# A change to a kernel

A Trainium2 kernel in raw Bass. Each change is traced through the code before it is run; then its result is given, and at the end why.

## The inputs

From the reference program:

~~~python
kernel_name = 'mk_xattn_ffn_d2_seqx_r4_72fc23'
~~~

The reference program's inputs, by name, type and shape:

~~~text
x: float32 [4, 512, 256]
ctx_1024: float32 [4, 512, 256]
L0_xattn_Wq: float32 [256, 256]
L0_xattn_bq: float32 [256]
L0_xattn_Wk: float32 [256, 256]
L0_xattn_bk: float32 [256]
L0_xattn_Wv: float32 [256, 256]
L0_xattn_bv: float32 [256]
L0_xattn_Wo: float32 [256, 256]
L0_xattn_bo: float32 [256]
L0_ffn_W_up: float32 [1024, 256]
L0_ffn_W_down: float32 [256, 1024]
L0_ffn_W_q: float32 [512, 256]
L0_ffn_keys: float32 [4, 64, 2, 64]
L0_ffn_down_embed: float32 [1024, 256]
L0_ffn_up_embed: float32 [1024, 256]
L1_xattn_Wq: float32 [256, 256]
L1_xattn_Wk: float32 [256, 256]
L1_xattn_Wv: float32 [256, 256]
L1_ffn_ln_gamma: float32 [256]
L1_ffn_ln_beta: float32 [256]
L1_ffn_gate_w: float32 [8, 256]
L1_ffn_w1: float32 [8, 512, 256]
L1_ffn_w2: float32 [8, 256, 512]
~~~

## The kernel

This version passes the check below. Parts that the changes do not touch are left out, as marked.

~~~python
from collections import Counter, namedtuple
from contextlib import ExitStack
import numpy as np
import concourse.bass as bass
from concourse import mybir
ALU = mybir.AluOpType
ACT = mybir.ActivationFunctionType
AX = mybir.AxisListType.X
F32 = mybir.dt.float32
F32R = mybir.dt.float32r
F16 = mybir.dt.float16
U32 = mybir.dt.uint32
P = 128
B, T, D = 4, 512, 256
TT, KC = T // P, D // P
H, DH = 16, 16
HG = 4
NG = H // HG
NU = NG * TT
# ... lines 20 to 27 left out
LASTU = B * NU
# ... lines 29 to 51 left out
XW = D + ME + 2
# ... lines 53 to 75 left out
    low = np.stack([(i % HALF) // DH == part for part in (1, 2)], 1).astype(np.float32)
    e = np.arange(ME)
    tab = np.zeros((P, NTAB), np.float32)
    def put(name, value):
        at, n = TAB[name]
        tab[:, at:at + n] = value
    put("expert", e)
    put("upto", (e[None, :] <= e[:-1, None]).reshape(-1))
    put("tile", np.arange(NTILE))
    put("row", i[:, None])
    put("base", CAP * e)
    put("token", P * np.arange(B * TT)[None, :] + i[:, None])
    return {
        "c_tab": tab, "c_before": (i[:, None] < i[None, :]).astype(np.float16),
        "c_ident": np.eye(P, dtype=np.float32),
        "c_dist": np.abs(i[:, None] - i[None, :]).astype(np.float32),
        "c_rows": rows, "c_low": low,
        "c_sel": sel.reshape(2 * NK, -1),
    }
Job = namedtuple("Job", "n kind b i by done bank after")
EMPTIED_BY_ACT = ("xt", "v", "on", "gt", "wr", "gb", "ns")
PREPARE = {-22: ("xt", 0), -21: ("xt", 1), -20: ("k", 0), -17: ("k", 1), -16: ("q", 0), -15: ("q", 1), -13: ("v", 0), -12: ("v", 1)}
PREPARE_SECOND = {-17: ("xt", 0), -16: ("xt", 1), -15: ("k", 0), -14: ("k", 1), -13: ("q", 0), -12: ("q", 1), -11: ("v", 0), -10: ("v", 1)}
FINISH = {21: ("on", 0), 22: ("on", 1), 23: ("wo", 0), 24: ("wo", 1)}
ROUTE = {25: ("gt", 0), 26: ("gt", 1), 27: ("gl", 0), 31: ("rk", 0)}
FIRST = (("xt", 0), ("xt", 1), ("k", 0), ("k", 1), ("q", 0))
START = {-3: ("q", 1), 8: ("wr", 0), 9: ("wr", 1), 13: ("gb", 0)}
MORE = {0: 6, 1: 6, 2: 6, 3: 5, 4: 5, 5: 5, 6: 5, 7: 5, 8: 5}
# ... lines 104 to 110 stand in the diff
STACKS = (None, 10, 12, 12)
NEXT_CTX = ((2, -9), (-LEAD, -9))
def attention_jobs():
    n, count, table, at, turn, last = 0, {"a": 0, "d": 0}, [], {}, Counter(), {}
    for L in range(2):
        steps = {}
        def add(U, kind, b, i):
            nonlocal n
            by = "a" if kind in EMPTIED_BY_ACT else "d"
            count[by] += 1
            banks = AHEAD if L == 0 and U != "first" and U < 0 else EARLY if L and U < 0 else JBANK
            bank = banks[turn[banks] % len(banks)]
            turn[banks] += 1
            job = Job(n, kind, b, i, by, count[by], bank, last.get(bank))
            at[L, kind, b, i] = last[bank] = job
            steps.setdefault(U, []).append(job)
            n += 1
        steps["first"] = []
        scored = 0
        for kind, i in FIRST if L == 0 else ():
            add("first", kind, 0, i)
        for U in STEPS[L]:
            steps.setdefault(U, [])
            extra = []
            for b in range(B):
                prepare = PREPARED[L][b]
                if b and U - NU * b in prepare:
                    extra.append((prepare[U - NU * b][0], b, prepare[U - NU * b][1]))
# ... lines 139 to 146 left out
            scores = [("s", n // (4 * NU), n % (4 * NU)) for n in range(scored, min(scored + more, 4 * LASTU))]
# ... lines 148 to 150 left out
            if U >= 6 and U % 4 == 2 and U - 6 < LASTU:
# ... lines 152 to 158 left out
            if U % 4 == 1 and L == 0 and 1 < U < LASTU - 3 or U % 4 == 1 and L and 0 <= U + 3 < LASTU:
# ... lines 160 to 162 left out
def front_order():
    order = []
    for s in range(NTL + 3):
# ... lines 166 to 169 left out
        if s % 2 and (s + 3) // 2 < NTL // 2:
            order.append(("xt", (s + 3) // 2, 0))
# ... lines 172 to 186 left out
class Own:
    def __init__(self, eng, sem):
        self.eng, self.sem, self.k = eng, sem, 0
    def __call__(self, ins):
        ins.then_inc(self.sem, 1)
        self.k += 1
    def wait(self):
        self.eng.wait_ge(self.sem, self.k)
def build(nc, a, out):
    ctx = ExitStack()
    with ctx:
        sb = lambda name, shape, dt=F32: ctx.enter_context(nc.sbuf_tensor(name, shape, dt))
        sem = lambda name: ctx.enter_context(nc.semaphore(name))
# ... lines 200 to 221 left out
        x_tok = sb("x_tok", [P, B, TT, D])
        on = sb("on", [P, TT, D])
# ... lines 224 to 244 left out
        eb = lambda name, shape, dt=F32: early.enter_context(nc.sbuf_tensor(name, shape, dt))
# ... lines 246 to 252 left out
        xn = eb("xn", [P, TT, D])
# ... lines 254 to 272 left out
        pay = sb("pay", [P, 2, TT, XW])
        xnT3 = sb("xnT3", [P, KC, T])
        mv3 = sb("mv3", [P, TT, 2])
        vv = sb("vv", [P, 2, TT])
        rs3 = sb("rs3", [P, 2, TT])
        lg = sb("lg", [P, TT, ME])
# ... lines 279 to 284 left out
        gz3 = sb("gz3", [P, TT])
# ... lines 286 to 318 left out
        xnb_first = [xn[:, 2 * p:2 * p + 2, :] for p in range(2)]
# ... lines 320 to 329 left out
        accT = xn[:].rearrange("p t d -> p (t d)")
        ffh = [on[:].rearrange("p t d -> p (t d)"), wff1[:, 1]]
        half_of = lambda buf, i: buf[:, 4 * i:4 * i + 4, :].rearrange("p a t -> p (a t)")
        ff1s = [half_of(sq, i).rearrange("p (k n) -> p k n", k=KC) for i in range(2)]
        downs = [half_of(sk, i).rearrange("p (k n) -> p k n", k=KC) for i in range(2)]
        wst_hl = [wst[:, i].rearrange("p (w i n) -> p w i n", w=2, i=2) for i in range(2)]
        raw = [moe_w[:, i].rearrange("p (w n) -> p w n", w=2) for i in range(2)]
        col = lambda name: tab[:, TAB[name][0]:sum(TAB[name])]
        st_rows = pt[:, 0:2, :]
        st_dist = pt[:, 3, 0:P]
        st_wq = wst[0:RD, 1, 0:8 * D].bitcast(F32).rearrange("p (a d) -> p a d", d=D)
        st_keys = wst[0:RD, 1, 8 * D:8 * D + RH * 2 * NK].bitcast(F32)
        wret_full = wst[:, 1, 2560:2560 + KC * RH * 2 * NK].rearrange("p (k n) -> p k n", k=KC).bitcast(F32)
        bo_full = wk[1][:, 0, :]
        bv_wide = last_up[:].rearrange("p (k m) -> p k m", k=KC)
        wfirst = wst[:, 0, 0:4 * KC * P].bitcast(F32).rearrange("p (w k e n) -> p w k e n", w=2, k=KC, e=2)
        bfirst = wst[:, 0, 3072:3080].bitcast(F32).rearrange("p (w i e) -> p w i e", w=2, i=2)
        low_rows = wst[:, 0, 3080:3082].bitcast(F32)
        first_high = wst[:, 0, 1024:1024 + 4 * T].rearrange("p (n t) -> p n t", n=4)
        st_sel = wst[:, 0, 0:2 * NX * YK].bitcast(F32)
        ps = ctx.enter_context(nc.psum_tensor("ps", [P, 8, 512], F32))
        table, at, jobs, emptied = attention_jobs()
        front = {item: n for n, item in enumerate(front_order())}
        order6 = front_order()
        pairs = {item: n for n, item in enumerate(ring_order())}
        order4 = ring_order()
        pair_of = lambda item: ps[:, 2 + 2 * (pairs[item] % 2):4 + 2 * (pairs[item] % 2), :].rearrange("p a t -> p (a t)")
        s_x = [sem(f"x_in{b}") for b in range(B)]
        s_ctx = [sem(f"ctx_in{i}") for i in range(2)]
        s_wk = sem("key_weights_in"); s_wqk = sem("query_weights_in"); s_w = sem("weights_in"); s_late = sem("late_weights_in"); s_ci = sem("consts_in")
        s_selin = sem("selector_in"); s_sel = sem("selector_ready")
# ... lines 361 to 367 stand in the diff
        s_st = sem("scoresT_psum"); s_e = sem("probs_ready")
        s_pv = sem("pv_psum"); s_near = sem("near_bias_applied"); s_nr = sem("near_bias_ready"); s_oT = sem("o_copied"); s_xb = sem("x_plus_bo"); s_res = sem("residual_added")
        s_n1 = sem("ln1_out"); s_wh = sem("weights_hi"); s_wl = sem("down_weights_split"); s_wl2 = sem("up_weights_split")
        s_front = sem("front_psum"); s_fe = sem("front_emptied"); s_xsl = sem("x_split")
        s_top = sem("top8_ready"); s_small = sem("top8_exp"); s_rz = sem("top8_sum"); s_cl = sem("clamped_pairs"); s_wc = sem("clamped_weight")
        s_tl = sem("sim_lo")
        s_S = sem("logit_psum"); s_pe = sem("p_exp"); s_pm = sem("p_masked")
        s_hd = sem("hd_psum"); s_u = sem("u_ready"); s_w4 = sem("expert_weights"); s_sum = sem("heads_added"); s_pown = sem("pool_own")
        s_f = sem("ff_psum"); s_fs = sem("ff_silu"); s_pre = sem("first_rows_low"); s_fd = sem("ff_down"); s_yu = sem("y_up"); s_x2 = sem("x2_ready")
        s_bh = sem("first_tiles_high"); s_cn = sem("first_norm_out"); s_v2 = sem("ln2_seed"); s_r2 = sem("ln2_rstd")
        s_zero = sem("expert_rows_zeroed"); s_tab = sem("tables_in");
        s_raw = [sem(f"raw_weights_in{i}") for i in range(2)]
        s_wsp = sem("expert_weights_split"); s_wxo = [sem(f"expert_weights_out{i}") for i in range(2)]; s_wx = [sem(f"expert_in{e}") for e in range(ME)]
        s_seed = sem("ln3_seed"); s_rs3 = sem("ln3_rstd"); s_ln3 = sem("ln3_out")
        s_gm = sem("gate_shifted"); s_ge = sem("gate_exp"); s_pick = sem("experts_picked")
        s_row = sem("sim_rows_ready"); s_rows = sem("expert_rows_known"); s_sent = [sem(f"rows_sent{i}") for i in range(2)]
        s_tile = sem("tile_tables"); s_xr = [sem(f"tile_in{i}") for i in range(3)]
        s_t1 = sem("tile_turned"); s_xh = sem("tile_hi"); s_xl = sem("tile_split")
        s_up = sem("up_psum"); s_gelu = sem("gelu_ready"); s_t2 = sem("gelu_turned")
        s_gh = sem("gelu_hi"); s_gl = sem("gelu_split"); s_dn = sem("down_psum")
        s_meta = sem("tile_rows_out"); s_y = sem("y_scaled"); s_yo = [sem(f"y_sent{i}") for i in range(3)]
        s_yin = [sem(f"y_in{i}") for i in range(4)]; s_fin = sem("out_ready")
        s_o = sem("out_stored")
        s_own = sem("dve_own")
        NQK, NW, NLATE, NCI = 2, 6, 9, 2
        x_split = lambda p: (s_jd, at[0, "nx", 0, p].done) if p < 2 else (s_xsl, p - 1)
        t_split = lambda n: (s_jd, at[0, "nt", 0, n].done) if n < 2 else (s_tl, n - 1)
        kcut = lambda w: w.rearrange("(k p) n -> p k n", p=P)
# ... lines 396 to 399 left out
        def _(sp):
# ... lines 401 to 410 left out
            def write_rows(L, b, kind, s):
# ... lines 412 to 414 left out
                else:
                    sp.wait_ge(s_jd, at[L, kind, b, s].done)
                dst = rows[L, b, j].rearrange("l p t -> p l t")
                alone, both = (0, slice(1, 3)) if kind == "k" else (2, slice(0, 2))
# ... lines 419 to 421 left out
            def load_stacks(L, b, g):
                if b:
                    sp.wait_ge(s_st, 2 * (LASTU * L + NU * (b - 1) + 4 * g + 3) + 2)
# ... lines 425 to 432 left out
            def load_max(L, b, g):
                n = NG * (B * L + b) + g
                sp.wait_ge(s_jd, at[L, "m", b, g].done)
# ... lines 436 to 438 left out
            def first_rows():
# ... lines 440 to 447 left out
                for g in range(NG):
# ... lines 449 to 454 left out
                for g in range(NG):
# ... lines 456 to 470 left out
            sp.dma_start(x_tok[:, 0], tokens(a["x"][0])).then_inc(s_x[0], 16)
# ... lines 472 to 479 left out
            for b in range(1, B):
                sp.dma_start(x_tok[:, b], tokens(a["x"][b])).then_inc(s_x[b], 16)
# ... lines 482 to 497 left out
            for g in range(2, NG):
# ... lines 499 to 512 left out
            sp.wait_ge(s_st, 4 * LASTU)
            sp.wait_ge(s_pv, 2 * LASTU)
# ... lines 515 to 517 left out
            for i in range(2):
                sp.wait_ge(s_sent[i], 16 * 2 * TT * 2)
# ... lines 520 to 531 left out
            for b in range(B):
                sp.wait_ge(s_fin, b + 1)
                sp.dma_start(tokens(out[b]), x_tok[:, b]).then_inc(s_o, 16)
            sp.wait_ge(s_o, 16 * B)
        @block.gpsimd
        def _(pool):
# ... lines 538 to 560 left out
            def wret_low(k):
                pool.wait_ge(s_ja, at[0, "wr", 0, k].done)
                pool.tensor_tensor(wret[:, 1, k, :], wret_full[:, k, :], wret[:, 0, k, :].bitcast(F32), ALU.subtract).then_inc(s_wrl, 1)
            def bias_out():
                pool.wait_ge(s_ja, at[0, "gb", 0, 0].done)
                pool.tensor_tensor(bo_bc[:], bo_full, bo_bc[:], ALU.add).then_inc(s_bo_bc, 1)
            def norm(L, b, blocks=range(TT)):
# ... lines 568 to 571 left out
                else:
                    pool.wait_ge(s_job, at[L, "xt", b - 1, 1].n + 1)
                for t in blocks:
                    pool.tensor_scalar(xn[:, t, :], x_tok[:, b, t, :], mv[:, b, t, 0:1], rstd[:, b, t:t + 1],
                                       ALU.subtract, ALU.mult).then_inc(s_ln, 1)
            def add_bo(b):
                if b == 0:
                    pool.wait_ge(s_bo_bc, 1)
                    pool.wait_ge(s_ln0, TT)
                else:
                    pool.wait_ge(s_ln, TT * b)
                pool.tensor_tensor(x_tok[:, b], x_tok[:, b], bo_bc[:].unsqueeze(1).broadcast_to([P, TT, D]), ALU.add).then_inc(s_xb, 1)
            pool.wait_ge(s_rows_in, 32)
            pool.wait_ge(s_conv, 3)
            for pairs_of in (slice(2, 4), slice(4, NPAIR)):
# ... lines 587 to 589 left out
            def rstd_newton():
                dst = rstd[:, 1:B, :].rearrange("p b t -> p (b t)")
                var, half = root[:, 0, TT:B * TT], root[:, 1, TT:B * TT]
                pool.wait_ge(s_lnv, 2)
# ... lines 594 to 612 left out
            def split_low(e, i2):
                i = e % 2
                pool.wait_ge(s_wsp, 3 * e + 1)
                pool.tensor_tensor(wst_hl[i][:, i2, 1], raw[i][:, i2], wst_hl[i][:, i2, 0].bitcast(F32), ALU.subtract).then_inc(s_wsp, 1)
# ... lines 617 to 642 left out
            for U in range(LASTU):
# ... lines 644 to 676 left out
            pool.tensor_tensor(ff1s[1], wff1[:], ff1s[0].bitcast(F32), ALU.subtract).then_inc(s_wl2, 1)
# ... lines 678 to 711 left out
                    add_heads(s - 2)
                if s < NTL:
                    clamped_pairs(s)
                if s in (10, 13):
                    rstd2_newton(s // 13, s // 13 + 1)
            def load_expert(e, i):
                n = EW // 4
                at_e = (ME - 1 - e) * EW
                pool.dma_start(wexp[:, at_e + i * n:at_e + (i + 1) * n].bitcast(F32), wx[e, :, i * n:(i + 1) * n]).then_inc(s_wx[e], 16)
            def ln3_newton(b):
                half = root[:, 0, 0:2 * TT]
                pool.wait_ge(s_seed, b + 1)
                for i in range(NEWTON):
                    own(pool.tensor_tensor(half, flat(rs3), flat(rs3), ALU.mult))
                    own.wait()
                    own(pool.tensor_tensor(half, half, flat(vv), ALU.mult))
                    own.wait()
                    own(pool.tensor_scalar(half, half, -0.5, 1.5, ALU.mult, ALU.add))
                    own.wait()
                    own(pool.tensor_tensor(flat(rs3), flat(rs3), half, ALU.mult))
                    own.wait()
                pool.sem_inc(s_rs3, 1)
            def norm3(b):
                pool.wait_ge(s_rs3, b + 1)
                if b >= 2:
                    pool.wait_ge(s_sent[b % 2], 16 * 2 * TT)
                for t in range(TT):
# ... lines 739 to 744 stand in the diff
                    for s in range(2):
                        pool.indirect_dma_start(xg, bass.IndirectOffsetOnAxis(ap=rowi[:, b, s, t:t + 1], axis=0), pay[:, b % 2, t, :], None,
# ... lines 747 to 753 stand in the diff
                    pool.tensor_tensor(x_tok[:, b, :, cols], x_tok[:, b, :, cols], on[:, :, cols], ALU.add).then_inc(s_res, 1)
                if U == 2:
                    rstd2_newton(2, 4)
                if U in (7, 23):
                    norm(1, 2 + (U - 7) // NU)
                b, part = divmod(U - 21, NU)
                if 0 <= b < B - 1 and part == 0:
                    ln3_newton(b)
                    norm3(b)
                b, part = divmod(U - 33, NU)
# ... lines 764 to 769 stand in the diff
                        pool.wait_ge(s_rowin, 16 * 2)
                    load_expert((U - 11) // 8, (U - 11) // 2 % 4)
                if U in range(41, 57, 2):
                    if U == 41:
                        pool.wait_ge(s_job, at[1, "v", B - 1, 1].n + 1)
                        pool.wait_ge(s_dw, rows_out(2 * B))
                    load_expert(2 + (U - 41) // 8, (U - 41) // 2 % 4)
            for j in range(NTILE):
                if j == 0:
                    pool.wait_ge(s_tile, 1)
                pool.wait_ge(s_meta, j + 1)
                pool.wait_ge(s_y, j + 1)
                pool.indirect_dma_start(yg, bass.IndirectOffsetOnAxis(ap=dest[:, j:j + 1], axis=0), yo[:, j % 3, :], None,
                                        bounds_check=2 * NTOK - 1, oob_is_err=False).then_inc(s_yo[j % 3], 16)
        @block.scalar
        def _(act):
            for dst, src in ((wk[0][:], kcut(a["wk0"])), (bqk[:, 1, :], a["bk"])):
                act.dma_start(dst, src).then_inc(s_wk, 16)
            for dst, src in ((wq[0][:], kcut(a["wq0"])), (bqk[:, 0, :], a["bq"]), (wv[0][:], kcut(a["wv0"]))):
                act.dma_start(dst, src).then_inc(s_wqk, 16)
            def empty(L, job):
                act.wait_ge(s_job, job.n + 1)
                src = ps[:, job.bank, :]
                if job.kind == "xt":
                    act.copy(xnT[:, job.i, :], src).then_inc(s_ja, 1)
                if job.kind == "on":
                    if L == 0 and job.b == B - 1 and job.i == 0:
                        act.wait_ge(s_top, 2)
# ... lines 798 to 806 left out
                if job.kind == "gt":
# ... lines 808 to 835 left out
            def attention(L):
# ... lines 837 to 845 left out
                for U in STEPS[L]:
                    Ug = LASTU * L + U
# ... lines 848 to 852 left out
                    if U >= 5 and U % 4 == 1 and U - 5 < LASTU:
# ... lines 854 to 865 left out
                    if L == 1 and U >= 30 and U % NU == 14 and U < 30 + LASTU:
                        act.wait_ge(s_gm, (U - 30) // NU + 1)
                        act.activation(ee[:], lg2[:], ACT.Exp).then_inc(s_ge, 1)
                    for half in range(2):
                        if 0 <= U < LASTU:
# ... lines 871 to 875 left out
                        if half == 0:
                            for job in table[L][U]:
                                if job.kind in ("xt", "k", "q", "v", "on", "gt", "wr", "gb", "nx", "ns", "nt"):
# ... lines 879 to 889 left out
            def first_query_rows(s):
                act.wait_ge(s_jd, at[0, "q", 0, s].done)
# ... lines 892 to 895 left out
            act.wait_ge(s_lnv, 1)
            act.activation(sd[:], mv[:, 0, :, 1], ACT.Sqrt, bias=eps[:]).then_inc(s_lnd, 1)
# ... lines 898 to 905 left out
            def x_high(p):
# ... lines 907 to 909 left out
                front_copy(xst[p % 4][:, 0].rearrange("p k t -> p (k t)"), ("xt", p, 0))
# ... lines 911 to 1021 left out
                    act.wait_ge(s_yo[j % 3], 16 * (j // 3))
                act.activation(yo[:, j % 3, :], ps[:, 6 + j % 2, 0:D], ACT.Copy, scale=wsel[:, j:j + 1]).then_inc(s_y, 1)
            act.wait_ge(s_tile, 1)
            tile_hi(0)
            for j in range(NTILE):
                gelu(j)
                if j + 1 < NTILE:
                    tile_hi(j + 1)
                if j >= 1:
                    scale(j - 1)
                gelu_hi(j)
            scale(NTILE - 1)
        @block.tensor
        def _(pe):
            def emptied_by(job):
                pe.wait_ge({"a": s_ja, "d": s_jd}[job.by], job.done)
            def bank_free(job):
                if job.after:
                    emptied_by(job.after)
            def last_ahead(L, bank):
                return max(job for U in STEPS[L] if U < 0 for job in table[L][U] if job.bank == bank)
            def products(dst, lhs, rhs, first, last):
                for i, j in ((0, 0), (0, 1), (1, 0)):
                    ins = pe.matmul(dst, lhs(i), rhs(j), start=(first and i == j == 0), stop=(last and i == 1))
                return ins
            def extra(L, job, part):
                b, i = job.b, job.i
                dst = ps[:, job.bank, :]
# ... lines 1050 to 1063 stand in the diff
                    pe.wait_ge(s_ja, at[1, "gt", b, 1].done)
                    for t in range(TT):
                        for k in range(KC):
                            ins = pe.matmul(dst[:, t * (ME + 1):(t + 1) * (ME + 1)], xnT3[:, k, t * P:(t + 1) * P], gw[:, k, :],
                                            start=(k == 0), stop=(k == KC - 1))
                    ins.then_inc(s_job, 1)
                if job.kind == "wr" and part == 0:
                    pe.wait_ge(s_wr, 16 * 2)
                    for h in range(RH):
                        for half in range(2):
                            p = 1 - half
                            ins = pe.matmul(dst[:, (2 * h + half) * NK:(2 * h + half + 1) * NK], st_wq[:, RH * p + h, i * P:(i + 1) * P],
                                            st_keys[:, (2 * h + p) * NK:(2 * h + p + 1) * NK], start=True, stop=True)
                    ins.then_inc(s_job, 1)
                if job.kind == "gb" and part == 0:
                    pe.wait_ge(s_gi, 1)
                    for k in range(KC):
                        ins = pe.matmul(dst[:, 0:D], bv_wide[:, k, :], wo[:, k, :], start=(k == 0), stop=(k == KC - 1))
                    for g, src in enumerate((gw[:, :, 0:ME], gwb[:])):
                        for k in range(KC):
                            ins = pe.matmul(dst[:, D + g * ME:D + (g + 1) * ME], ones[:], src[:, k, :], start=(k == 0), stop=(k == KC - 1))
                    ins.then_inc(s_job, 1)
                if job.kind == "nx" and part == 0:
                    pe.wait_ge(s_n1, 2 * i + 2)
                    for k in range(KC):
                        for t in range(2):
                            ins = pe.transpose(dst[:, (2 * k + t) * P:(2 * k + t + 1) * P], xnb_first[i][:, t, k * P:(k + 1) * P], ident[:])
                    ins.then_inc(s_job, 1)
                if job.kind == "ns" and part == 0:
                    pe.wait_ge(s_wrl, KC)
                    pe.wait_ge(s_jd, at[0, "nx", 0, 0].done)
# ... lines 1095 to 1097 left out
                if job.kind == "nt" and part == 0:
                    pe.wait_ge(s_ja, at[0, "ns", 0, i].done)
# ... lines 1100 to 1109 left out
                if job.kind in "kq":
# ... lines 1111 to 1113 left out
                    if part == 0 and job.kind == "q":
                        pe.wait_ge(s_ja, at[L, "xt", b, 1].done)
# ... lines 1116 to 1118 left out
                if job.kind in ("v", "wo"):
                    w, src = (wv[L], ctxT[:, b % 2]) if job.kind == "v" else (wo, xnT)
                    if job.kind == "wo" and part == 0:
                        pe.wait_ge(s_ja, at[L, "on", b, 1].done)
# ... lines 1123 to 1127 left out
            def score(L, job):
# ... lines 1129 to 1136 left out
                r = slice(HALF * s, HALF * s + MROW[L])
                pe.matmul(ps[:, job.bank, :], sq[r, pair, t * P:(t + 1) * P], sk[r, pair, :], start=True, stop=True).then_inc(s_job, 1)
            def scores_by_key(L, U, half):
                b, u = divmod(U, NU)
                g, c = divmod(u, TT)
                n = NG * (B * L + b) + g
                if c == 0 and half == 0:
                    pe.wait_ge(s_mr[n % 2], 32 * (n // 2 + 1))
                if U:
                    pe.wait_ge(s_e, 2 * (LASTU * L + U - 1) + half + 1)
                pair = 2 * g + half
                for s in range(2):
                    r = slice(HALF * s, HALF * s + MROW[L] + 1)
                    ins = pe.matmul(ps[:, 2 + 2 * half + s, :], sk[r, pair, c * P:(c + 1) * P], sq[r, pair, :], start=True, stop=True)
                ins.then_inc(s_st, 1)
            def values(L, U):
                b, u = divmod(U, NU)
                g, c = divmod(u, TT)
                Ug = LASTU * L + U
# ... lines 1156 to 1159 left out
                if u == 0 and (b or L == 0):
                    pe.wait_ge(s_ja, at[L, "v", b, 1].done)
# ... lines 1162 to 1169 left out
            def turn_out(L, job):
                bank_free(job)
                pe.wait_ge(s_oT, NG * (B * L + job.b) + job.i + 1)
# ... lines 1173 to 1178 left out
            def turn_max(L, job):
                bank_free(job)
                pe.wait_ge(s_jd, at[L, "s", job.b, 16 * job.i + 15].done)
                n = NG * (B * L + job.b) + job.i
# ... lines 1183 to 1189 left out
            def attention(L):
# ... lines 1191 to 1202 left out
                for job in table[L]["first"]:
                    if job.kind == "k" and job.i == 1:
                        pe.wait_ge(s_conv, 2)
                        pe.wait_ge(s_wqk, 16 * 3)
                        pe.wait_ge(s_ja, at[0, "xt", 0, 1].done)
# ... lines 1208 to 1212 left out
                for U in STEPS[L]:
# ... lines 1214 to 1218 left out
                    if L and U in BUSY:
                        keep_busy(BUSY[U])
# ... lines 1221 to 1226 left out
                    extras = [job for job in jobs if job not in around and job.kind in ("xt", "k", "q", "v", "on", "wo", "gt", "gl", "rk", "wr", "gb", "nx", "ns", "nt")]
                    keys = 0 <= U < LASTU
# ... lines 1229 to 1244 left out
                    if 1 <= U <= LASTU:
# ... lines 1246 to 1254 left out
            def front_free(item):
                n = front[item]
                if n:
                    pe.wait_ge(s_fe, n)
                    kind, m, _ = order6[n - 1]
                    if kind == "xt":
# ... lines 1261 to 1271 left out
            def turn_norm(p):
                front_free(("xt", p, 0))
# ... lines 1274 to 1278 left out
            def similarity(n):
                front_free(("sim", n, 0))
                pe.wait_ge(*x_split(n // 2))
                tok = slice((n % 2) * P, (n % 2 + 1) * P)
# ... lines 1283 to 1291 left out
            def hidden(n):
# ... lines 1293 to 1296 left out
                tok = slice((n % 2) * P, (n % 2 + 1) * P)
# ... lines 1298 to 1346 left out
            pe.wait_ge(s_jd, at[0, "wo", B - 1, 1].done)
# ... lines 1348 to 1472 left out
        def _(dve):
            own = Own(dve, s_own)
            def own_wait(ins):
                own(ins)
                own.wait()
# ... lines 1478 to 1502 left out
            def empty(L, job):
# ... lines 1504 to 1506 left out
                if job.kind == "s":
                    v, r = divmod(i, 4)
                    n = NG * (B * L + b) + v // 4
                    col = 8 * (r % 2) + 4 * (v // 2 % 2) + 2 * (v % 2) + r // 2
                    dve.tensor_reduce(negmax[:, n % 2, col:col + 1], src, AX, ALU.max, negate=True).then_inc(s_jd, 1)
                if job.kind in ("k", "q"):
                    which = int(job.kind == "k")
                    j = 2 * which + i
                    dve.wait_ge(s_hi, 4 * (B * L + b - L) + {"k": 0, "q": 2}[job.kind] + i + 1)
                    dve.scalar_tensor_tensor(out=hl[:, j, 1], in0=src, scalar=0.0 if L else bqk[:, which, i:i + 1], in1=hl[:, j, 0].bitcast(F32),
                                             op0=ALU.max if L else ALU.add, op1=ALU.subtract).then_inc(s_jd, 1)
                if job.kind == "nx":
                    dve.wait_ge(s_bh, i + 1)
                    dve.tensor_tensor(xst[i][:, 1].rearrange("p k t -> p (k t)"), src,
                                      xst[i][:, 0].rearrange("p k t -> p (k t)").bitcast(F32), ALU.subtract).then_inc(s_jd, 1)
                if job.kind == "nt":
                    dve.wait_ge(s_bh, 2 + i + 1)
                    dve.tensor_tensor(turned[i][:, 1], src, turned[i][:, 0].bitcast(F32), ALU.subtract).then_inc(s_jd, 1)
                if job.kind == "m":
                    n = NG * (B * L + b) + i
                    if n >= 2:
                        dve.wait_ge(s_mr[n % 2], 32 * (n // 2))
                    dve.tensor_copy(m_sb[:, n % 2, :], src[0:HG * TT, 0:P]).then_inc(s_jd, 1)
                if job.kind == "ot":
                    o4 = src.rearrange("p (t j c) -> p t j c", t=TT, j=HG)
                    if b or i:
                        dve.wait_ge(s_jd, at[L, "ot", (NG * b + i - 1) // NG, (i - 1) % NG].done)
                    own(dve.reciprocal(rec[:], o4[:, :, :, DH]))
                    own.wait()
                    if L == 1 and b:
# ... lines 1537 to 1542 stand in the diff
                    place_tokens(job, src)
                if job.kind == "wo":
                    if i == 0:
                        dve.wait_ge(s_xb, b + 1)
                    dst = x_tok[:, b, 2 * i:2 * i + 2, :].rearrange("p t d -> p (t d)")
                    dve.tensor_tensor(dst, src, dst, ALU.add).then_inc(s_jd, 1)
            def attention(L):
                if L == 0:
                    batch_stats(1)
                    first_pairs("k")
                    batch_stats(2)
                for job in table[L]["first"]:
                    if job.kind == "k" and job.i == 1:
                        first_pairs("q")
                    if job.by == "d":
                        empty(L, job)
                for U in STEPS[L]:
                    if L and U == -2:
                        add_pair(NTL // 2 - 1)
                    for job in table[L][U]:
                        if job.by == "d":
                            empty(L, job)
                    if L and U == 1:
                        rstd2_seed(2, 4)
                    if L == 0 and U == -1:
                        batch_stats(3)
                        root_seed(rstd[:, 1:B, :].rearrange("p b t -> p (b t)"), mv[:, 1:B, :, 1], root[:, 0, TT:B * TT]).then_inc(s_lnv, 1)
                    b, part = divmod(U - 26, NU)
                    if L == 0 and 0 <= b < 3 and part in (0, 1):
                        if part == 0:
                            dve.wait_ge(s_jd, at[0, "wo", b, 1].done)
                        stats(TT * b, x_tok[:, b], range(2 * part, 2 * part + 2))
# ... lines 1575 to 1585 left out
                    if L == 1 and 0 <= b < B:
                        if part in (0, 1):
                            dve.wait_ge(s_res, NG * (b + 1))
                            stats(0, x_tok[:, b], range(2 * part, 2 * part + 2))
# ... lines 1590 to 1603 left out
            def first_pairs(kind):
# ... lines 1605 to 1609 left out
                for e in range(2):
                    n = 2 * (1 - which) + e
                    dve.wait_ge(s_fpl, n + 1)
                    for s in range(2):
                        r = slice(HALF * s, HALF * s + BROW)
                        dve.scalar_tensor_tensor(out=(sk if which else sq)[r, e, :], in0=ps[r, 2 + n, :], scalar=bfirst[r, which, 0, e:e + 1],
                                                 in1=first_high[r, n, :].bitcast(F32), op0=ALU.add, op1=ALU.subtract).then_inc(s_fp, 1)
            def norm1_first(p):
                dve.wait_ge(s_job, at[0, "xt", B - 1, 1].n + 1)
                dve.wait_ge(s_jd, at[0, "wo", 0, 1].done)
                for t in range(2 * p, 2 * p + 2):
                    dve.tensor_scalar(xnb_first[p][:, t % 2, :], x_tok[:, 0, t, :], mv1[:, t, 0:1], rstd1[:, t:t + 1], ALU.subtract, ALU.mult).then_inc(s_n1, 1)
            def top8(n):
# ... lines 1623 to 1625 left out
                dve.wait_ge(*(s_ja, at[0, "ns", 0, n].done) if n < 2 else (s_fe, front["sim", n, 0] + 1))
# ... lines 1627 to 1641 left out
                own(dve.tensor_tensor(ex[:, r, 0:2 * RH, :], both, both[:, :, 0:1].broadcast_to([P, 2 * RH, 8]), ALU.subtract))
# ... lines 1643 to 1647 left out
                own(dve.tensor_tensor(ex[:, r, 2 * RH:3 * RH, :], v8[:, r], v8[:, r, :, 0:1].broadcast_to([P, RH, 8]), ALU.subtract))
                own.wait()
                dve.sem_inc(s_top, 1)
            def first_weights(which):
                w = (wq, wk)[which][0]
                for k in range(KC):
                    for e in range(2):
                        own(dve.tensor_copy(wfirst[:, which, k, e, :].rearrange("p (s i c) -> p s i c", s=2, i=4),
                                            w[:, k, :].rearrange("p (s c e) -> p s c e", s=2, e=NPAIR)[:, :, :, e].unsqueeze(2).broadcast_to([P, 2, 4, DH])))
                own.wait()
            def batch_stats(b):
                dve.wait_ge(s_x[b], 16)
                stats(TT * b, x_tok[:, b], range(TT))
                moments(TT * b, mv[:, b])
            def first_norm():
                dve.wait_ge(s_rstd, 1)
                for t in range(TT):
                    dve.tensor_scalar(xn[:, t, :], x_tok[:, 0, t, :], mv[:, 0, t, 0:1], rstd[:, 0, t:t + 1],
                                      ALU.subtract, ALU.mult).then_inc(s_ln0, 1)
            def ln3_variance(b):
                if b:
                    dve.wait_ge(s_ln3, TT * b)
                moments(0, mv3)
                own(dve.tensor_copy(vv[:, 0, :], mv3[:, :, 1]))
                own_wait(dve.tensor_scalar(gz3[:], mv3[:, :, 1], EPS, None, ALU.add))
            def ln3_root(b):
                own_wait(dve.reciprocal(gz3[:], gz3[:]))
                own_wait(dve.tensor_tensor(vv[:, 1, :], mv3[:, :, 1], gz3[:], ALU.mult))
                if b < B - 1:
# ... lines 1677 to 1697 stand in the diff
                for t in range(TT):
                    own(dve.max(mx8[:, t, :], lg[:, t, :]))
                own.wait()
                dve.tensor_tensor(lg2[:], lg[:], mx8[:, :, 0:1].broadcast_to([P, TT, ME]), ALU.subtract).then_inc(s_gm, 1)
            def gate_index(b):
                for t in range(TT):
                    own(dve.max_index(mi8[:, t, :], mx8[:, t, :], lg[:, t, :]))
                own.wait()
                own(dve.tensor_copy(two_e[:], mi8[:, :, 0:2].rearrange("p t i -> p i t")))
            def gate_pick(b):
# ... lines 1708 to 1713 stand in the diff
                dve.tensor_tensor(pick16[:], pick[:, 0], pick[:, 1], ALU.add).then_inc(s_pick, 1)
            def gate_weights(b):
                dve.wait_ge(s_ge, b + 1)
                own_wait(dve.tensor_reduce(gz[:], ee[:], AX, ALU.add))
                own(dve.reciprocal(gz[:], gz[:]))
                dve.wait_ge(s_pick, b + 1)
                own_wait(dve.tensor_tensor(ee[:], ee[:], pick16[:], ALU.mult))
                own(dve.tensor_tensor(pay[:, b % 2, :, D:D + ME], ee[:], per_t(gz[:]), ALU.mult))
            def place_tokens(job, src):
                b = job.b
                src = src[:, 0:(TT + 1) * ME].rearrange("p (t e) -> p t e", e=ME)
                count = col("base") if b == 0 else base[:]
                own_wait(dve.tensor_tensor(place[:], src[:, 0:TT], count.unsqueeze(1).broadcast_to([P, TT, ME]), ALU.add))
                dve.tensor_tensor(base[:], src[:, TT], count, ALU.add).then_inc(s_jd, 1)
            def place_rows(b):
                own_wait(dve.tensor_tensor(pick_row[:], pick[:], place[:].unsqueeze(1).broadcast_to([P, 2, TT, ME]), ALU.mult))
                own_wait(dve.tensor_reduce(rowf[:], pick_row[:], AX, ALU.add))
                own_wait(dve.tensor_copy(rowi[:, b], rowf[:]))
                dve.sem_inc(s_rows, 1)
            def tile_tables():
                per_tile = lambda v, n: v.unsqueeze(1).broadcast_to([P, NTILE, n])
                per_e = lambda v, n: v.unsqueeze(2).broadcast_to([P, NTILE, n])
                dve.wait_ge(s_jd, at[1, "rk", B - 1, 0].done)
                own_wait(dve.tensor_tensor(cnt[:], base[:], col("base"), ALU.subtract))
                own_wait(dve.tensor_scalar(cnti[:], cnt[:], float(P - 1), None, ALU.add))
                own_wait(dve.tensor_scalar(cnti[:], cnti[:], 7, None, ALU.logical_shift_right))
                own_wait(dve.tensor_copy(tiles[:], cnti[:]))
# ... lines 1741 to 1748 left out
                own_wait(dve.tensor_tensor(tile_s[:], col("tile"), tile_s[:], ALU.subtract))
# ... lines 1750 to 1759 left out
            stats(0, x_tok[:, 0], range(TT))
            moments(0, mv[:, 0])
            dve.sem_inc(s_lnv, 1)
# ... lines 1763 to 1765 left out
            dve.wait_ge(s_lnd, 1)
            dve.reciprocal(rstd[:, 0, :], sd[:]).then_inc(s_rstd, 1)
# ... lines 1768 to 1776 left out
            def norm1(p):
                if p > 2:
                    dve.wait_ge(s_front, front["xt", p - 1, 0] + 1)
                for i in range(2):
                    n = 2 * p + i
                    dve.tensor_scalar(xnb[:, i, :], x_tok[:, n // TT, n % TT, :], mv1[:, n, 0:1], rstd1[:, n:n + 1], ALU.subtract, ALU.mult).then_inc(s_n1, 1)
            def x_low(p):
                dve.wait_ge(s_fe, front["xt", p, 0] + 1)
                dve.tensor_tensor(xst[p % 4][:, 1].rearrange("p k t -> p (k t)"), ps[:, FRONT, :],
                                  xst[p % 4][:, 0].rearrange("p k t -> p (k t)").bitcast(F32), ALU.subtract).then_inc(s_xsl, 1)
            def turned_low(n):
                dve.wait_ge(s_fe, front["T", n, 0] + 1)
                dve.tensor_tensor(turned[n % 2][:, 1], ps[:, FRONT, :], turned[n % 2][:, 0].bitcast(F32), ALU.subtract).then_inc(s_tl, 1)
# ... lines 1790 to 1792 left out
                dve.scalar_tensor_tensor(out=w, in0=pair_of(("S", n, h)), scalar=thr[:, n % RING, h:h + 1], in1=w, op0=ALU.is_ge, op1=ALU.mult).then_inc(s_pm, 1)
# ... lines 1794 to 1811 left out
            def add_pair(p):
                b, t = 2 * p // TT, 2 * p % TT
                dst = x_tok[:, b, t:t + 2, :].rearrange("p t d -> p (t d)")
# ... lines 1815 to 1818 left out
                for i in range(2):
                    own(dve.scalar_tensor_tensor(out=x_tok[:, b, t + i, :], in0=last_up[:], scalar=wc[:, 2 * p + i:2 * p + i + 1], in1=x_tok[:, b, t + i, :],
                                                 op0=ALU.mult, op1=ALU.add))
                own.wait()
                for i in range(2):
                    own(dve.bn_stats(st6[:, 2 * p + i, :], x_tok[:, b, t + i, :]))
# ... lines 1825 to 1833 left out
            dve.wait_ge(s_jd, at[0, "wo", B - 1, 1].done)
            dve.wait_ge(s_wh, 1)
            dve.tensor_tensor(downs[1], wdown_e[:], downs[0].bitcast(F32), ALU.subtract).then_inc(s_wl, 1)
            def row_low(kind, i):
                dve.wait_ge(s_fe, front[kind, 0, i] + 1)
                j = 2 * (kind == "k") + i
                dve.scalar_tensor_tensor(out=hl[:, j, 1], in0=ps[:, FRONT, :], scalar=0.0, in1=hl[:, j, 0].bitcast(F32),
                                         op0=ALU.max, op1=ALU.subtract).then_inc(s_pre, 1)
            def first_cx(i):
                dve.wait_ge(s_front, front[("cx", 0, 0) if i else ("xt", NTL // 2 - 1, 0)] + 1)
                for t in range(2 * i, 2 * i + 2):
                    dve.tensor_scalar(xnb[:, t % 2, :], x_tok[:, 0, t, :], mv[:, 0, t, 0:1], rstd[:, 0, t:t + 1], ALU.subtract, ALU.mult).then_inc(s_cn, 1)
            for s in range(NTL):
# ... lines 1847 to 1850 left out
                if s == 1:
                    stats(3 * TT, x_tok[:, 3], range(TT))
# ... lines 1853 to 1883 left out
            def tile_low(j):
                dve.wait_ge(s_xh, j + 1)
                dve.tensor_tensor(xhl[:, j % 2, 1, :], ps[:, j % 2, 0:D], xhl[:, j % 2, 0, :].bitcast(F32), ALU.subtract).then_inc(s_xl, 1)
            def gelu_low(j):
                dve.wait_ge(s_gh, j + 1)
                dve.tensor_tensor(ghl[:, j % 2, 1, :], ps[:, 4 + j % 2, :], ghl[:, j % 2, 0, :].bitcast(F32), ALU.subtract).then_inc(s_gl, 1)
# ... lines 1890 to 1906 left out
            for b in range(B):
                dve.wait_ge(s_yin[b], 32)
                own_wait(dve.tensor_tensor(x_tok[:, b], x_tok[:, b], yfin[:, b, 0], ALU.add))
                dve.tensor_tensor(x_tok[:, b], x_tok[:, b], yfin[:, b, 1], ALU.add).then_inc(s_fin, 1)
def layout(i):
    c = np.ascontiguousarray
    f = lambda n: np.asarray(i[n])
    cols = lambda v: c(v.reshape(KC, P).T)
# ... lines 1915 to 1926 left out
    return {
# ... lines 1928 to 1930 left out
        "bq": cols(f("L0_xattn_bq")[order]), "bk": cols(f("L0_xattn_bk")[order]), "bv": cols(f("L0_xattn_bv")), "bo": c(f("L0_xattn_bo")),
# ... lines 1932 to 1935 left out
        "gate": c(f("L1_ffn_gate_w").T), "gamma": cols(f("L1_ffn_ln_gamma")), "beta": cols(f("L1_ffn_ln_beta")),
# ... lines 1937 to 1948 left out
~~~

## The check

Each version is built for the chip and then run in the instruction-level simulator with its race detector on. The run must end, and the outputs must be finite and agree with the reference within bounds. A version can fail by a data race, a semaphore race, a deadlock, NaN or inf, wrong values, a read of memory that it has not written, or a refusal by the build. The simulator fills memory that was never written with NaN and refuses most reads of bytes that still belong to an earlier tile.

## Change 1, to the kernel above

~~~diff
--- before.py
+++ after.py
@@ -104,7 +104,7 @@
 AHEAD_B = {58: ("nx", 0), 59: ("nx", 1), 60: ("ns", 0), 61: ("ns", 1), 62: ("nt", 0), 63: ("nt", 1)}
 SPLIT_OUT = (8, 15, 20, 27, 32, 39, 44, 51)
 LOAD_RAW = (15, 16, 22, 28, 34, 40)
-BUSY = {LASTU + 5: 7, LASTU + 13: 2}
+BUSY = {LASTU + 5: 2, LASTU + 13: 3}
 STEPS = (range(-HG, LASTU + 9), range(-LEAD, LASTU + 18))
 PREPARE_1 = {-18: ("k", 0), -17: ("k", 1), -14: ("xt", 0), -13: ("xt", 1), -12: ("q", 0), -11: ("q", 1), -10: ("v", 0), -9: ("v", 1)}
 PREPARED = ((None, PREPARE_1, PREPARE, PREPARE), (None, PREPARE_SECOND, PREPARE, PREPARE))
@@ -361,7 +361,7 @@
         s_conv = sem("consts_ready"); s_ms = sem("memsets_done"); s_fps = sem("first_pairs_psum"); s_fpl = sem("first_pairs_high"); s_fp = sem("first_pairs_stacked"); s_fb = sem("first_pairs_bias_in"); s_wf = sem("first_weights_arranged")
         s_wrl = sem("wret_split"); s_gi = sem("gate_weights_scaled"); s_wr = sem("ret_weights_in"); s_dk = sem("first_key_rows_written"); s_rows_in = sem("row_patterns_in"); s_crow = sem("const_rows_ready"); s_crowp = sem("const_rows_ready_later"); s_one = sem("one_row_ready"); s_rowin = sem("one_rows_in")
         s_bo_bc = sem("bo_ready"); s_va0 = sem("v_pads_ready")
-        s_lnv = sem("ln_var"); s_lnd = sem("ln_sd"); s_rstd = sem("ln_rstd"); s_ln = sem("ln_out"); s_ln0 = sem("ln_out_first"); s_ln3l = sem("ln3_out_last")
+        s_lnv = sem("ln_var"); s_lnd = sem("ln_sd"); s_rstd = sem("ln_rstd"); s_ln = sem("ln_out"); s_ln0 = sem("ln_out_first")
         s_job = sem("job_psum"); s_jd = sem("job_emptied_dve"); s_ja = sem("job_emptied_act")
         s_hi = sem("qk_high"); s_dw = sem("rows_written"); s_ld = [sem(f"stack_in{g}") for g in range(NG)]
         s_mr = [sem(f"max_rows_in{i}") for i in range(2)]
@@ -739,6 +739,7 @@
                     pool.tensor_scalar(pay[:, b % 2, t, 0:D], x_tok[:, b, t, :], mv3[:, t, 0:1], rs3[:, 0, t:t + 1],
                                        ALU.subtract, ALU.mult).then_inc(s_ln3, 1)
             def send_rows(b, blocks):
+                pool.wait_ge(s_ln3, TT * (b + 1))
                 pool.wait_ge(s_rows, b + 1)
                 pool.wait_ge(s_zero, 64)
                 for t in blocks:
@@ -747,7 +748,7 @@
                                                 bounds_check=XROWS - 1, oob_is_err=False).then_inc(s_sent[b % 2], 16)
             norm(1, 1)
             for U in STEPS[1]:
-                if U >= 6 and U % 4 == 2 and U - 6 < LASTU:
+                if U >= 6 and U % 4 == 2 and U - 6 < LASTU - 4:
                     b, g = divmod((U - 6) // 4, NG)
                     cols = slice(64 * g, 64 * g + 64)
                     pool.wait_ge(s_jd, at[1, "ot", b, g].done)
@@ -764,6 +765,7 @@
                 if 0 <= b < B - 1 and part < TT:
                     send_rows(b, (part,))
                 if b == B - 1:
+                    norm3(b)
                     send_rows(b, range(TT))
                 if U in range(11, 27, 2):
                     if U == 11:
@@ -1050,14 +1052,14 @@
                 if part == 0:
                     bank_free(job)
                 if job.kind in ("xt", "on", "gt") and part == 0:
-                    src = {"xt": xn, "on": on, "gt": pay[:, b % 2]}[job.kind]
+                    src = {"xt": xn, "on": on, "gt": x_tok[:, b]}[job.kind]
                     if job.kind == "on":
                         pe.wait_ge(s_jd, at[L, "ot", b, NG - 1].done)
                     for t in range(TT):
                         if job.kind == "xt" and i == 0:
                             pe.wait_ge(s_ln if b else s_ln0, TT * ((B - 1) * L + b - 1 if b else L) + t + 1)
-                        if job.kind == "gt" and i == 0:
-                            pe.wait_ge(*(s_ln3, TT * b + t + 1) if b < B - 1 else (s_ln3l, t + 1))
+                        if job.kind == "gt" and i == 0 and t == 0:
+                            pe.wait_ge(s_res, NG * (b + 1))
                         ins = pe.transpose(dst[:, t * P:(t + 1) * P], src[:, t, i * P:(i + 1) * P], ident[:])
                     ins.then_inc(s_job, 1)
                 if job.kind == "gl" and part == 0:
@@ -1537,6 +1539,10 @@
                         dve.wait_ge(s_res, NG * (b - 1) + i + 1)
                     dve.tensor_tensor(on[:, :, 64 * i:64 * (i + 1)].rearrange("p t (j c) -> p t j c", c=DH), o4[:, :, :, 0:DH],
                                       rec[:].unsqueeze(3).broadcast_to([P, TT, HG, DH]), ALU.mult).then_inc(s_jd, 1)
+                    if (L, b, i) == (1, B - 1, NG - 1):
+                        cols = slice(64 * i, 64 * i + 64)
+                        dve.wait_ge(s_jd, job.done)
+                        dve.tensor_tensor(x_tok[:, b, :, cols], x_tok[:, b, :, cols], on[:, :, cols], ALU.add).then_inc(s_res, 1)
                 if job.kind == "gl":
                     gate_logits(job, src)
                 if job.kind == "rk":
@@ -1677,21 +1683,16 @@
                     root_seed(flat(rs3), flat(vv), flat(vv)).then_inc(s_seed, 1)
                 else:
                     inverse_root(flat(rs3), flat(vv)).then_inc(s_rs3, 1)
-                if b == B - 1:
-                    dve.wait_ge(s_rs3, B)
-                    dve.wait_ge(s_sent[b % 2], 16 * 2 * TT)
-                    for t in range(TT):
-                        dve.tensor_scalar(pay[:, b % 2, t, 0:D], x_tok[:, b, t, :], mv3[:, t, 0:1], rs3[:, 0, t:t + 1],
-                                          ALU.subtract, ALU.mult).then_inc(s_ln3l, 1)
             per_e = lambda v: v.unsqueeze(1).broadcast_to([P, TT, ME])
             per_t = lambda v: v.unsqueeze(2).broadcast_to([P, TT, ME])
             def gate_logits(job, src):
                 src = src[:, 0:TT * (ME + 1)].rearrange("p (t e) -> p t e", e=ME + 1)
                 dve.wait_ge(s_rs3, job.b + 1)
+                own(dve.tensor_tensor(gz3[:], rs3[:, 0, :], rs3[:, 1, :], ALU.mult))
                 own_wait(dve.tensor_tensor(lg2[:], src[:, :, ME:ME + 1].broadcast_to([P, TT, ME]), per_e(gbc[:, 0, :]), ALU.mult))
                 dve.tensor_tensor(lg[:], src[:, :, 0:ME], lg2[:], ALU.subtract).then_inc(s_jd, 1)
                 dve.wait_ge(s_jd, job.done)
-                own_wait(dve.tensor_tensor(lg[:], lg[:], per_t(rs3[:, 1, :]), ALU.mult))
+                own_wait(dve.tensor_tensor(lg[:], lg[:], per_t(gz3[:]), ALU.mult))
                 own(dve.tensor_tensor(lg[:], lg[:], per_e(gbc[:, 1, :]), ALU.add))
             def gate_top(b):
                 own.wait()
@@ -1708,6 +1709,8 @@
                 own.wait()
                 for i in range(2):
                     own(dve.tensor_tensor(pick[:, i], per_e(col("expert")), per_t(two_e[:, i, :]), ALU.is_equal))
+                if b >= 2:
+                    dve.wait_ge(s_sent[b % 2], 16 * 2 * TT)
                 own(dve.tensor_copy(pay[:, b % 2, :, D + ME + 1], two_e[:, 0, :]))
                 own(dve.tensor_copy(pay[:, b % 2, :, D + ME], col("token")[:, TT * b:TT * (b + 1)]))
                 own.wait()
~~~

### Trace

1. Hunks in order.
- BUSY: `keep_busy` counts at U=69 (7 to 2) and U=77 (2 to 3).
- Semaphore `s_ln3l` is dropped.
- `send_rows` gains a wait on `s_ln3`.
- The Pool residual loop stops at `LASTU - 4`.
- Pool calls `norm3(b)` for b=3.
- PE's "gt" transposes read `x_tok[:, b]` instead of `pay` and wait on `s_res`.
- DVE's last "ot" job adds `on` into `x_tok` and increments `s_res`.
- `ln3_root` loses the b=3 normalisation into `pay`.
- `gate_logits` forms `gz3 = rs3[:,0]*rs3[:,1]` and scales by it.
- `gate_pick` waits on `s_sent` for b>=2.

2. BUSY. Only the argument of `keep_busy` moves, to 2 and 3, both inside the earlier range 2..7. Its body is left out. Nothing printed makes a count matter to another engine.

3. Count of `s_res`. B=4, NG=4, NU=16, LASTU=64. Pool's condition gives U=6, 10, ..., 62, which is 15 increments. The dropped trip is U=66, (b,g)=(3,3). DVE adds one for `(L,b,i) == (1, 3, 3)`, so the total is still 16. Printed waits are 4, 8, 12, 16 (`NG*(b+1)`) and, in "ot", `NG*(b-1)+i+1`, at most 12. Can DVE's increment meet a wait for 12 early? Before its last "ot" DVE itself waits for `s_res` >= 4*2+3+1 = 12, all from Pool, so no. A wait for 16 needs all fifteen of Pool's plus DVE's, in whatever order they arrive. No printed wait asks for 13, 14 or 15. The shared semaphore is unambiguous.

4. The new DVE add. The preceding instruction writes `on` cols 192:256 and increments `s_jd`; `dve.wait_ge(s_jd, job.done)` then waits for its completion. This is the semaphore the Trainium skill requires for a same-engine read-after-write on the Vector engine ("VectorE: DVE Perf Modes"). Pool may still be adding b=3 cols 128:192 at U=62, and these are disjoint bytes. Pool's earlier read of `x_tok[:,3]` in `norm(1, 3)` at U=23 increments `s_ln`, which PE awaits before the "xt" job that leads through q to this "ot". The last earlier writer of `x_tok[:,3]` cols 192:256 is DVE's, with `own.wait()` in `add_pair`. All operands are fp32 SBUF from partition 0.

5. Can DVE wait for its own future increment? `stats(0, x_tok[:, 3], ...)` waits `s_res` 16. In the version before, Pool could supply the 16th only after DVE's last "ot", so that job already stands earlier in DVE's program. The new increment belongs to that same job. No self-wait.

6. PE "gt". It waits `s_res` >= 4(b+1) at i=0, t=0; for b=0 that is 4 (Pool at U=18), and "gt" is at U=25. For b=3 it is 16, at U=73. All four column groups of batch b are then added, so each transpose reads finished bytes; i=1 follows on the same engine. The next printed write to `x_tok` of that batch is the final add after `s_yin`, which depends on the expert rows and so on routing. No overwrite is open.

7. Mathematics. Before: pay=(x-m)*r0, and logits=(pay.W - mean(pay)*colsum)*r1 + bias. Now: (x.W - mean(x)*colsum)*r0*r1 + bias, which is equal if column ME of `gw` is the mean column and `gbc[:,0]` the column sums. `gbc` is made with `ones` on `gw[:, :, 0:ME]`, and the same ones turn `gwb` into a bias, which fits plain sums. The value of column ME is in lines left out. In the old form mean(pay) is near zero, so a wrong scale there would barely have shown. This is a residual uncertainty, not a shown fault. Rounding grows only mildly when the mean is moderate.

8. `gz3`. The first `own(...)` is followed by `own_wait(...)`, whose wait counts both instructions. The read of `gz3` comes after that and after a wait on `s_jd`. Could `ln3_variance`/`ln3_root` hold a live `gz3` across this point? Pool's `ln3_newton(b)` at U=21+16b needs the seed from that root, "gl" is at U=27+16b, and the next seed is wanted at U=37+16b. For b=3, `gate_logits` waits `s_rs3` 4, which `ln3_root(3)` on this engine must already have issued, as the old PE wait on `s_ln3l` also required. `rs3` is not overwritten until a later seed, behind the `own_wait`. Closed.

9. Pool `norm3(3)`. `divmod(U-33,16)` gives b=3 only for U=81, and STEPS[1] ends at 81, so it runs once. It waits `s_rs3` 4 (Pool supplied 3, DVE's inverse root the fourth) and `s_sent[1]` 128. `send_rows(1)` at U=49..52 issues 8 DMAs, 8*16=128. Its reads of `x_tok` cols 192:256 are ordered through `stats`, then the root, then `s_rs3`. `mv3` was completed with own waits. `s_ln3` reaches 16.

10. `send_rows`. The new wait is `s_ln3` 4(b+1): 4 at U=33 after `norm3(0)` at U=21; 12 at U=65 after U=53; 16 at U=81. All producers precede on Pool. The wait replaces the old chain through PE, so the DMA sees landed rows.

11. Payload tail columns. DVE formerly reached them behind PE's wait on the normalised rows. Now `gate_pick(2)` waits `s_sent[0]` 128 from `send_rows(0)` at U=33..36, and `gate_pick(3)` waits `s_sent[1]` 128. Could later sends fill those counts early? `send_rows(b)` needs `s_rows` b+1, which comes after `gate_pick(b)`. `gate_weights` writes D:D+ME after waiting `s_pick`, incremented by `gate_pick`, hence also behind it. For b=0 and 1 the slot is fresh. Pool's cols 0:D are disjoint from DVE's tail writes.

12. Deadlock over these waits: DVE at b=3 needs Pool through U=62; Pool there needs `s_rows` 2 and seeds of earlier batches. At U=81 Pool needs `s_rs3` 4 and `s_rows` 4, neither of which depends on Pool's own U=81 work now that PE no longer waits for the rows. No cycle. `ln3_variance(3)` waits `s_ln3` 12, reached at U=53.

13. Weighing: every removed wait has a printed replacement. The riskiest new access is DVE's tail write into `pay` while an earlier scatter may be reading it, closed by `dve.wait_ge(s_sent[b % 2], 16 * 2 * TT)`. The remaining doubt is the unseen mean column and routing near ties. The forecast is that the version passes.

Verdict before the run: it passes the check (chance of passing: 87 in 100).

### Result

The version passed the check. It also gave the right result on a Trainium2 chip.

## Why change 1 passed

A near version failed with a data race:

~~~text
RaceCondition: Single-core race (core 0)
WRITE(pay) without proper synchronization with prior op READ(pay) that updates rows_sent0 to 32, but this WRITE only waited on rows_sent0 >= 0. The prior op is SDMA packets on SWDGE queue 0 (qPoolDynamic) engines 0,1,2,3,4,5,6,7,8,9,10,11,12,13,14,15 (#47 on engine 0).
Prior Instruction I-1917 :  PL DMACopy out=[dt.float32@expert_rows_set:[[266, 21376], [1, 266]]] in=[dt.float32@pay_set:[[2128, 128], [1, 266]], dt.uint32@rowi_set+4:[[32, 128], [1, 1]], R[Pool_val_21375_1915]] queue=qPoolDynamic mode=Copy oob_is_err=False cce_op=AluOpType.bypass single_packet=False ant_dge_precooked=False  update:S[rows_sent0]+=16
[cut]
~~~

From that version to this one:

~~~diff
--- before.py
+++ after.py
@@ -1710,4 +1710,6 @@
                 for i in range(2):
                     own(dve.tensor_tensor(pick[:, i], per_e(col("expert")), per_t(two_e[:, i, :]), ALU.is_equal))
+                if b >= 2:
+                    dve.wait_ge(s_sent[b % 2], 16 * 2 * TT)
                 own(dve.tensor_copy(pay[:, b % 2, :, D + ME + 1], two_e[:, 0, :]))
                 own(dve.tensor_copy(pay[:, b % 2, :, D + ME], col("token")[:, TT * b:TT * (b + 1)]))
~~~

The easy break is in the tail columns of `pay`. PE used to transpose "gt" from `pay`. It therefore waited on `s_ln3` (or `s_ln3l`), and those increments came after a wait for the slot's earlier scatters. That chain also delayed DVE's tail writes. PE now reads `x_tok[:, b]` after `s_res`, so DVE can reach `gate_pick(2)` while `send_rows(0)` still reads `pay[:, 0]`.

The line `dve.wait_ge(s_sent[b % 2], 16 * 2 * TT)` under `if b >= 2` restores the order. It asks for 128, which is exactly the eight scatters of batch `b - 2`. Batch `b` cannot add to that count early, because `send_rows(b)` waits for `s_rows`, raised after `gate_pick(b)`. `gate_weights` writes its columns behind `s_pick`, and so behind the same wait.

The near version lacks these two lines. Its message names a read of `pay` by a DMA that brings `rows_sent0` to 32, and a write that waited only for `rows_sent0 >= 0`. The read is the second scatter of batch 0. The write is likely the `two_e` copy of batch 2, as the cut message does not name it. The message shows how far the write had waited, and the Trainium skill's DMA page agrees: a wait on the DMA's semaphore orders a later access only at the full completion count.

The trace in hindsight. The forecast was right, and step 11 decided it. It found that the old protection of the tail columns ran through PE, counted 8*16=128, and showed that later sends cannot fill the count and that `gate_weights` follows `s_pick`. Steps 3, 9 and 10 recount correctly: 15 Pool increments plus one, `norm3(3)` only at U=81, and `s_ln3` at 16.



Step 2 rests on the unseen body of `keep_busy`, step 7 on the unseen column ME of `gw`, step 4 partly on cut lines of `add_pair`, and step 8 partly on cut lines that place the `gz3` writers. The pass settles step 7's doubt for the inputs tested. The clean checker run settles the ordering doubts in the simulator, and the chip run gave the right result.

To carry over. When a consumer is moved off a staging buffer, list which writes to other columns of that buffer were ordered only through the consumer's wait. Check that each comes behind a wait for the full count of the DMAs still reading the slot.
